# A change to a kernel

A Trainium2 kernel in raw Bass. Each change is traced through the code before it is run; then its result is given, and at the end why.

## The inputs

From the reference program:

~~~python
kernel_name = 'mk_prb_d1_jaxref_r4_0e6463'
~~~

The reference program's inputs, by name, type and shape:

~~~text
L0_attn_x: float32 [4, 2048, 256]
L0_attn_Wq: float32 [256, 256]
L0_attn_Wk: float32 [256, 256]
L0_attn_Wv: float32 [256, 256]
L0_attn_Wo: float32 [256, 256]
L0_ffn_w_gate: float32 [704, 256]
L0_ffn_w_up: float32 [704, 256]
L0_ffn_w_down: float32 [256, 704]
~~~

## The kernel

This version passes the check below. Parts that the changes do not touch are left out, as marked.

~~~python
from contextlib import ExitStack
import numpy as np
import concourse.bass as bass
from concourse import mybir
from concourse.bass import ds
ALU = mybir.AluOpType
ACT = mybir.ActivationFunctionType
F32 = mybir.dt.float32
I32 = mybir.dt.int32
BF16 = mybir.dt.bfloat16
AX = mybir.AxisListType
P = 128
BATCH, SEQ, DIM, HEADS, INNER = 4, 2048, 256, 16, 704
HEAD = DIM // HEADS
KT = DIM // P
GROUP = 512
GT = GROUP // P
TILES = BATCH * SEQ // P
GROUPS = BATCH * SEQ // GROUP
HG = 4
HGS = HEADS // HG
GU = 2 * INNER
IT = -(-INNER // P)
FP4_BLOCK = 16
FP4_DOWN = 1.0 - 2.0 ** -21
LN_EPS = 1e-5
MASK = -3.0e38
PARTS = 3
TERMS_Q = (0, 1, 2, 0, 1, 0)
TERMS_K = (0, 0, 0, 1, 1, 2)
TERMS = len(TERMS_Q)
ROWS = TERMS * HEAD
ROWS_M = ROWS + PARTS
VW = 2 * HEAD
QB = SEQ // GROUP
KB = SEQ // P
ITERS = HGS * BATCH
OUTW = HG * HEAD
OT = GT * OUTW
LEAD = 0.48
class Chain:
    def __init__(self, eng, sem):
        self.eng, self.sem, self.base, self.n = eng, sem, 0, 0
    def enter(self, base):
        self.base, self.n = base, 0
    def __call__(self, ins):
        self.n += 1
        ins.then_inc(self.sem, 1)
        self.eng.wait_ge(self.sem, self.base + self.n)
def await_on(sp, passed, sem, value):
    sp.wait_ge(sem, value)
    sp.sem_inc(passed, 1)
def fp4(nc, link, src, out, amax, scale, inv, scaled, magic):
    shape = [src.shape[0], src.shape[1] // FP4_BLOCK, FP4_BLOCK]
    def blocks(ap):
        return ap.rearrange("p (n b) -> p n b", b=FP4_BLOCK)
    def spread(ap):
        return ap.unsqueeze(2).broadcast_to(shape)
    link(nc.vector.tensor_reduce(amax, blocks(src), AX.X, ALU.max, apply_absolute_value=True))
    nc.vector.tensor_scalar(scale, amax, 1.0 / 6.0, 1e-12, ALU.mult, ALU.max)
    link(nc.vector.tensor_scalar(inv, amax, 1.0 / (6.0 * FP4_DOWN), 1e-12 / FP4_DOWN, ALU.mult, ALU.max))
    link(nc.vector.reciprocal(inv, inv))
    link(nc.vector.tensor_tensor(blocks(scaled), blocks(src), spread(inv), ALU.mult))
    link(nc.vector.tensor_scalar(magic.bitcast(I32), scaled.bitcast(I32), 0x7FFFFFFF, None, ALU.bitwise_and))
    link(nc.vector.tensor_scalar(magic, magic, 1.25, 2.0 ** 22, ALU.max, ALU.mult))
    link(nc.vector.tensor_tensor(scaled, scaled, magic, ALU.add))
    link(nc.vector.tensor_tensor(scaled, scaled, magic, ALU.subtract))
    return nc.vector.tensor_tensor(blocks(out), blocks(scaled), spread(scale), ALU.mult)
FP4_LINKS = 8
def norm_ffn_qkv(nc, d, x_all, woT, identf):
    with ExitStack() as ctx:
        def sb(name, shape, dtype=F32):
            return ctx.enter_context(nc.sbuf_tensor(name, shape, dtype))
        def sem(name):
            return ctx.enter_context(nc.semaphore(name))
        gu = ctx.enter_context(nc.psum_tensor("gu", [P, 2, 3 * 512], F32))
        misc = ctx.enter_context(nc.psum_tensor("misc", [P, 2, 512], F32))
# ... lines 78 to 80 left out
        stats = sb("stats", [P, TILES, 6])
        mean = sb("mean", [P, TILES])
        std = sb("std", [P, TILES])
        var = sb("var", [P, TILES])
        rstd = sb("rstd", [P, TILES])
        nmr = sb("nmr", [P, TILES])
        xn = sb("xn", [P, GT, DIM])
        xq = sb("xq", [P, GT, DIM])
        xT = sb("xT", [P, 2 * KT, GROUP])
        silu = sb("silu", [P, 2, INNER])
        hid = sb("hid", [P, INNER])
        hq = sb("hq", [P, 2, IT * P])
        hT = sb("hT", [P, 2, IT, P])
        amax = sb("amax", [P, INNER // FP4_BLOCK])
        scale = sb("scale", [P, INNER // FP4_BLOCK])
        inv = sb("inv", [P, INNER // FP4_BLOCK])
        scaled = sb("scaled", [P, INNER])
        magic = sb("magic", [P, INNER])
        raw = sb("raw", [P, 4, GROUP])
        turned = sb("turned", [P, 4, GROUP])
# ... lines 101 to 103 left out
        wd_raw = sb("wd_raw", [P, KT, INNER])
# ... lines 105 to 109 left out
        dve_chain = sem("dve_chain")
        pool_chain = sem("pool_chain")
        w_quantised = sem("w_quantised")
        w_turned = sem("w_turned")
        w_taken = [sem("w_taken0"), sem("w_taken1")]
        var_ready = sem("var_ready")
        std_ready = sem("std_ready")
        ln_ready = sem("ln_ready")
        xn_ready = sem("xn_ready")
# ... lines 119 to 136 left out
        block = ctx.enter_context(nc.Block())
        HALF = GT // 2
        ahead = [("x", 0), ("x", 1)] + [("qk", f) for f in range(4)]
        lead = [(*job, 0) for job in ahead] + [("v", 0, 0)]
        def jobs(more):
            now = [("xq", 0), ("xq", 1), ("gu", 0), ("gu", 1), ("v", 1), ("v", 2), ("h0", 0), ("h1", 0), ("gu", 2),
                   ("down", 0), ("h0", 1), ("h1", 1), ("gu", 3), ("down", 1), ("h0", 2), ("h1", 2), ("v", 3)]
            early, late = ([(*job, 1) for job in part if more] for part in (ahead[:4], ahead[4:]))
            return ([(*job, 0) for job in now] + early + [("down", 2, 0)] + late + [("h0", 3, 0), ("h1", 3, 0)]
                    + [("v", 0, 1)] * more + [("down", 3, 0)])
        def numbered(step):
            return {job: n for n, job in enumerate(job for job in step if job[0] != "gu")}
        LEAD = len(lead)
        job_no = {None: numbered(lead), True: numbered(jobs(True)), False: numbered(jobs(False))}
        BANK_JOBS = len(job_no[True]) // 2
        assert len(job_no[True]) % 2 == 0
        def bank_use(g, more, job):
            n = job_no[more][job]
            if more is None:
                return n % 2, n // 2
            return (LEAD + n) % 2, g * BANK_JOBS + (LEAD + n) // 2
        w_jobs = [("gu", k, r) for k in range(KT) for r in (0, 4, 8)] + [("down", i, 0) for i in (0, 2, 4, 5)]
        def wait_full(eng, g, more, job):
            bank, uses = bank_use(g, more, job)
            eng.wait_ge(bank_full[bank], uses + 1)
        def wait_taken(eng, g, more, job):
            bank, uses = bank_use(g, more, job)
            eng.wait_ge(bank_free[bank], uses + 2)
        @block.sync
        def _(sp):
            sp.dma_start(wgu_raw, d["w_gu"].rearrange("(r p) k -> p r k", p=P)).then_inc(w_loaded, 16)
            sp.dma_start(wd_raw[:], d["w_down"].rearrange("(r p) k -> p r k", p=P)).then_inc(w_loaded, 16)
            sp.dma_start(identf[:], d["identf"]).then_inc(w_loaded, 16)
            sp.dma_start(wqkvT[:], d["wqkvT"].rearrange("(t p) n -> p t n", p=P)).then_inc(w_loaded, 16)
            sp.dma_start(woT[:], d["woT"].rearrange("(t p) n -> p t n", p=P)).then_inc(w_loaded, 16)
            xr = d["x"].rearrange("(t p) k -> p t k", p=P)
            for g in range(GROUPS):
                sp.dma_start(x_all[:, g * GT:(g + 1) * GT, :], xr[:, g * GT:(g + 1) * GT, :]).then_inc(x_loaded, 16)
            def group(g, more):
                await_on(sp, sp_passed, rope_ready, g + 1)
                sp.dma_start(cs[:, 0, :], d["cos"][:, ds(g * GROUP, GROUP)]).then_inc(cs_loaded, 16)
                sp.dma_start(cs[:, 1, :], d["sin"][:, ds(g * GROUP, GROUP)]).then_inc(cs_loaded, 16)
                for p, (ready, start) in enumerate(((part1_ready, 0), (part2_ready, 0), (part3_ready, 1))):
                    await_on(sp, sp_passed, ready, g + 1 + start)
                    for half in range(2):
                        for f in range(4):
                            dst = d["qkp"][p, f // 2, 2 * (f % 2) + half, ds(g, 1)].rearrange("a r c -> (a r) c")
                            sp.dma_start(dst, parts[64 * half:64 * half + 64, p, f, :]).then_inc(parts_stored, 16)
                for t in (GT - 2, GT - 1):
                    wait_taken(sp, g, more, ("v", t, 0))
                    sp.sem_inc(sp_passed, 1)
                sp.dma_start(d["vscr"][:, ds(g, 1)].rearrange("h g p c -> p (h g) c"),
                             vt[:].rearrange("p h t a b -> p h (t a b)")).then_inc(v_stored, 16)
# ... lines 190 to 195 left out
        def _(pe):
            pe.wait_ge(w_loaded, 5 * 16)
            for n, (kind, a, r0) in enumerate(w_jobs):
                if n >= 2:
                    pe.wait_ge(w_taken[n % 2], n // 2)
                pe.wait_ge(w_quantised, 1 if kind == "gu" else 2)
                if kind == "gu":
                    for r in range(r0, min(r0 + 4, GU // P)):
# ... lines 204 to 211 left out
                mm.then_inc(w_turned, 1)
            pe.wait_ge(w_taken[0], len(w_jobs) // 2)
            pe.wait_ge(w_taken[1], len(w_jobs) // 2)
            pe.wait_ge(pads_set, 2)
            def job(g, more, kind, t, ahead):
                group = ahead if g is None else g + ahead
                if kind == "gu":
                    wait_taken(pe, g, more, ("xq", t // HALF, 0))
                    pe.wait_ge(gu_free, group * GT + t + 1)
                    for c0 in range(0, GU, 512):
                        w = min(512, GU - c0)
                        for k in range(KT):
                            mm = nc.tensor.matmul(gu[:, t % 2, c0:c0 + w], xT[:, KT + k, t * P:(t + 1) * P],
                                                  wguT[:, k, c0:c0 + w], start=(k == 0), stop=(k == KT - 1))
                    mm.then_inc(gu_full, 1)
                    return
                b, uses = bank_use(g, more, (kind, t, ahead))
                bank = misc[:, b, :]
                if kind == "x":
                    pe.wait_ge(xn_ready, group * GT + HALF * (t + 1))
                elif kind == "xq":
                    pe.wait_ge(xq_ready, group * 2 + t + 1)
                elif kind == "qk" and t == 0:
                    wait_taken(pe, g, more, ("x", 0, ahead))
                    wait_taken(pe, g, more, ("x", 1, ahead))
                elif kind == "h0":
                    pe.wait_ge(hq_ready, group * GT + t + 1)
                elif kind == "down":
                    wait_taken(pe, g, more, ("h0", t, 0))
                    wait_taken(pe, g, more, ("h1", t, 0))
                pe.wait_ge(bank_free[b], uses + 1)
                if kind in ("x", "xq"):
                    for c in range(KT * HALF):
                        src = (xn if kind == "x" else xq)[:, t * HALF + c % HALF, (c // HALF) * P:(c // HALF + 1) * P]
                        mm = nc.tensor.transpose(bank[:, c * P:(c + 1) * P], src, identf[:])
                elif kind == "qk":
                    for k in range(KT):
                        mm = nc.tensor.matmul(bank, wqkvT[:, k, t * P:(t + 1) * P], xT[:, k, :],
                                              start=(k == 0), stop=(k == KT - 1))
                elif kind == "v":
                    for k in range(KT):
                        mm = nc.tensor.matmul(bank[:, 0:DIM], xT[:, k, t * P:(t + 1) * P],
                                              wqkvT[:, k, 2 * DIM:3 * DIM], start=(k == 0), stop=(k == KT - 1))
                elif kind in ("h0", "h1"):
                    for i in range(4) if kind == "h0" else range(4, IT):
                        mm = nc.tensor.transpose(bank[:, (i % 4) * P:(i % 4 + 1) * P],
                                                 hq[:, t % 2, i * P:(i + 1) * P], identf[:])
                else:
                    for i in range(IT):
                        mm = nc.tensor.matmul(bank[:, 0:DIM], hT[:, t % 2, i, :], wdT[:, i, :],
                                              start=(i == 0), stop=(i == IT - 1))
                mm.then_inc(bank_full[b], 1)
            for kind, t, ahead in lead:
                job(None, None, kind, t, ahead)
            with pe.Fori(0, GROUPS - 1) as g:
                for kind, t, ahead in jobs(True):
                    job(g, True, kind, t, ahead)
            for kind, t, ahead in jobs(False):
                job(GROUPS - 1, False, kind, t, ahead)
        @block.scalar
        def _(act):
            for n, (kind, a, r0) in enumerate(w_jobs):
                act.wait_ge(w_turned, n + 1)
                if kind == "gu":
                    w = min(4, GU // P - r0) * P
# ... lines 277 to 280 left out
                else:
                    w = min(P, INNER - a * P)
                    nc.scalar.copy(wdT[0:w, a, :], misc[0:w, n % 2, 0:DIM]).then_inc(w_taken[n % 2], 1)
            act.wait_ge(var_ready, 1)
            nc.scalar.activation(std[:], var[:], ACT.Sqrt).then_inc(std_ready, 1)
            def norm(g, t):
                nc.scalar.activation(xn[:, t, :], x_all[:, ds(g * GT + t, 1), :].rearrange("p a b -> p (a b)"),
                                     ACT.Identity, scale=rstd[:, ds(g * GT + t, 1)],
                                     bias=nmr[:, ds(g * GT + t, 1)]).then_inc(xn_ready, 1)
            act.wait_ge(ln_ready, 1)
            for t in range(GT):
                norm(0, t)
            def take(g, more, kind, t, ahead):
                group = ahead if g is None else g + ahead
                bank = misc[:, bank_use(g, more, (kind, t, ahead))[0], :]
                wait_full(act, g, more, (kind, t, ahead))
                if kind in ("x", "xq"):
                    k0 = 0 if kind == "x" else KT
                    dst = xT[:, k0:k0 + KT, t * HALF * P:(t + 1) * HALF * P]
                    src = bank.rearrange("p (k c) -> p k c", c=HALF * P)
                elif kind == "qk":
                    if t == 0:
                        act.wait_ge(rest_ready, group + 1)
                    dst, src = raw[:, t, :], bank
                elif kind == "v":
                    if t == 0:
                        act.wait_ge(v_stored, group * 16 + 1)
                    dst = vt[:, :, t, :, 0:HEAD]
                    src = bank[:, 0:DIM].rearrange("p (g h e) -> p g h e", g=HGS, h=HG)
                elif kind == "h0":
                    dst, src = hT[:, t % 2, 0:4, :], bank.rearrange("p (k c) -> p k c", c=P)
                else:
                    dst = hT[:, t % 2, 4:IT, :]
                    src = bank[:, 0:(IT - 4) * P].rearrange("p (k c) -> p k c", c=P)
                nc.scalar.copy(dst, src).then_inc(bank_free[bank_use(g, more, (kind, t, ahead))[0]], 1)
            def group(g, more):
                for kind, t, ahead in jobs(more):
                    if kind == "gu":
                        act.wait_ge(gu_full, g * GT + t + 1)
                        nc.scalar.activation(silu[:, t % 2, :], gu[:, t % 2, 0:INNER], ACT.Silu).then_inc(silu_ready, 1)
                        if t == 1 and more:
                            for u in range(GT):
                                norm(g + 1, u)
                        if t == 2:
                            act.wait_ge(rope_ready, g + 2)
                            act.wait_ge(parts_stored, g * (PARTS * 8 * 16) + 1)
                            nc.scalar.copy(parts[:, 0, :, :], raw[:]).then_inc(part1_ready, 1)
                        if t == 3:
                            act.wait_ge(rest_ready, g + 2)
                            nc.scalar.copy(parts[:, 1, :, :], turned[:]).then_inc(part2_ready, 1)
                    elif kind != "down":
                        take(g, more, kind, t, ahead)
            for kind, t, ahead in lead:
                take(None, None, kind, t, ahead)
            with act.Fori(0, GROUPS - 1) as g:
                group(g, True)
            group(GROUPS - 1, False)
        @block.gpsimd
        def _(pool):
# ... lines 340 to 344 left out
            with pool.Fori(0, GROUPS) as g:
                pool.wait_ge(turn_ready, g + 1)
                pool.wait_ge(cs_loaded, g * 32 + 32)
                nc.gpsimd.tensor_tensor(raw[:], raw[:], cs[:, 0, :].unsqueeze(1).broadcast_to(wide),
                                        ALU.mult).then_inc(pool_chain, 1)
                nc.gpsimd.tensor_tensor(turned[:], turned[:], cs[:, 1, :].unsqueeze(1).broadcast_to(wide),
                                        ALU.mult).then_inc(pool_chain, 1)
                pool.wait_ge(pool_chain, g * 2 + 2)
                nc.gpsimd.tensor_tensor(raw[:], raw[:], turned[:], ALU.add).then_inc(rope_ready, 1)
                pool.wait_ge(part1_ready, g + 1)
                nc.gpsimd.tensor_tensor(turned[:], raw[:], parts[:, 0, :, :], ALU.subtract).then_inc(rest_ready, 1)
                pool.wait_ge(part2_ready, g + 1)
                nc.gpsimd.tensor_tensor(parts[:, 2, :, :], turned[:], parts[:, 1, :, :],
                                        ALU.subtract).then_inc(part3_ready, 1)
        @block.vector
        def _(dve):
            link = Chain(dve, dve_chain)
            nc.vector.memset(wdT[64:P, IT - 1, :], 0.0)
            nc.vector.memset(hq[:, :, INNER:IT * P], 0.0).then_inc(pads_set, 1)
            dve.wait_ge(w_loaded, 5 * 16)
            wide = wgu_raw.rearrange("p r k -> p (r k)")
            for c in range(0, GU // P * DIM, INNER):
                b = INNER // FP4_BLOCK
                last = fp4(nc, link, wide[:, c:c + INNER], wide[:, c:c + INNER], amax[:, 0:b], scale[:, 0:b],
                           inv[:, 0:b], scaled[:, 0:INNER], magic[:, 0:INNER])
                if c < GU // P * DIM - INNER:
                    link(last)
            last.then_inc(w_quantised, 1)
            dve.wait_ge(w_quantised, 1)
            for k in range(KT):
                last = fp4(nc, link, wd_raw[:, k, :], wd_raw[:, k, :], amax[:, 0:b], scale[:, 0:b],
                           inv[:, 0:b], scaled[:, 0:INNER], magic[:, 0:INNER])
                if k < KT - 1:
                    link(last)
            last.then_inc(w_quantised, 1)
            dve.wait_ge(w_quantised, 2)
            dve.wait_ge(x_loaded, GROUPS * 16)
            for t in range(TILES):
                last = nc.vector.bn_stats(stats[:, t, :], x_all[:, t, :])
            link(last)
            even, odd = stats[:, :, 0:3], stats[:, :, 3:6]
            nc.vector.tensor_tensor(mean[:], even[:, :, 1], odd[:, :, 1], ALU.add)
            nc.vector.tensor_tensor(std[:], even[:, :, 1], odd[:, :, 1], ALU.subtract)
            link(nc.vector.tensor_tensor(var[:], even[:, :, 2], odd[:, :, 2], ALU.add))
            nc.vector.tensor_scalar(mean[:], mean[:], 0.5, None, ALU.mult)
            nc.vector.tensor_scalar(var[:], var[:], 1.0 / DIM, LN_EPS, ALU.mult, ALU.add)
            link(nc.vector.scalar_tensor_tensor(out=std[:], in0=std[:], scalar=0.25, in1=std[:],
                                                op0=ALU.mult, op1=ALU.mult))
            nc.vector.tensor_tensor(var[:], var[:], std[:], ALU.add).then_inc(var_ready, 1)
            dve.wait_ge(std_ready, 1)
            link(nc.vector.reciprocal(rstd[:], std[:]))
            link(nc.vector.tensor_tensor(nmr[:], rstd[:], rstd[:], ALU.mult))
            link(nc.vector.tensor_tensor(nmr[:], nmr[:], var[:], ALU.mult))
            link(nc.vector.tensor_scalar(nmr[:], nmr[:], -0.5, 1.5, ALU.mult, ALU.add))
            link(nc.vector.tensor_tensor(rstd[:], rstd[:], nmr[:], ALU.mult))
            nc.vector.scalar_tensor_tensor(out=nmr[:], in0=mean[:], scalar=-1.0, in1=rstd[:],
                                           op0=ALU.mult, op1=ALU.mult).then_inc(ln_ready, 1)
            before = link.n
            def quantise_x(g, half, before=None):
                dve.wait_ge(xn_ready, g * GT + HALF * (half + 1))
                if before is not None:
                    wait_full(dve, before, True, ("xq", half, 0))
                w = HALF * DIM
                b = w // FP4_BLOCK
                src, dst = (a[:, half * HALF:(half + 1) * HALF, :].rearrange("p t k -> p (t k)") for a in (xn, xq))
                fp4(nc, link, src, dst, amax[:, 0:b], scale[:, 0:b], inv[:, 0:b], scaled[:, 0:w],
                    magic[:, 0:w]).then_inc(xq_ready, 1)
            def turn(g, before):
                more, ahead = (None, 0) if before is None else (True, 1)
                wait_taken(dve, before, more, ("qk", 2, ahead))
                wait_taken(dve, before, more, ("qk", 3, ahead))
                dve.wait_ge(part3_ready, g + 1)
                nc.vector.memset(idle[:], 0.0)
                nc.vector.stream_shuffle(turned[:].rearrange("p a b -> p (a b)"), raw[:].rearrange("p a b -> p (a b)"),
                                         [i ^ (HEAD // 2) for i in range(32)]).then_inc(turn_ready, 1)
            def hidden(g, more, t):
                dve.wait_ge(silu_ready, g * GT + t + 1)
                nc.vector.tensor_tensor(hid[:], silu[:, t % 2, :], gu[:, t % 2, INNER:GU], ALU.mult).then_inc(gu_free, 1)
                dve.wait_ge(gu_free, g * GT + t + 3)
                if t >= 2:
                    wait_full(dve, g, more, ("h1", t - 2, 0))
                b = INNER // FP4_BLOCK
                fp4(nc, link, hid[:], hq[:, t % 2, 0:INNER], amax[:, 0:b], scale[:, 0:b], inv[:, 0:b],
                    scaled[:, 0:INNER], magic[:, 0:INNER]).then_inc(hq_ready, 1)
            def add_down(g, more, t):
                b, _ = bank_use(g, more, ("down", t, 0))
                wait_full(dve, g, more, ("down", t, 0))
                xt = x_all[:, ds(g * GT + t, 1), :].rearrange("p a b -> p (a b)")
                nc.vector.tensor_tensor(xt, misc[:, b, 0:DIM], xt, ALU.add).then_inc(bank_free[b], 1)
            quantise_x(0, 0)
            quantise_x(0, 1)
            turn(0, None)
            first = link.n
            per_group = FP4_LINKS * (GT + 2)
            def group(g, more):
                link.enter(g * per_group + first)
                hidden(g, more, 0)
                hidden(g, more, 1)
                add_down(g, more, 0)
                hidden(g, more, 2)
                add_down(g, more, 1)
                hidden(g, more, 3)
                if more:
                    quantise_x(g + 1, 0, g)
                add_down(g, more, 2)
                if more:
                    quantise_x(g + 1, 1, g)
                    turn(g + 1, g)
                add_down(g, more, 3)
                assert link.n == (per_group if more else per_group - 2 * FP4_LINKS)
# ... lines 455 to 457 left out
def attention_plan():
    tiles, n = [], 0
# ... lines 460 to 468 left out
                n += 1
        tiles.append(("top", qb))
    def cost(e):
        return e[6] * e[7] + 64 if e[0] == "tile" else 0
    all_cost, first, spent = sum(cost(e) for e in tiles), 0, 0
    while spent < LEAD * all_cost:
        spent += cost(tiles[first])
        first += 1
    events, rows, since = [], [], 0
    for t in [(*t, 0) for t in tiles[first:]] + [(*t, 1) for t in tiles[:first]]:
        events.append(t)
        since += 1
        if t[0] == "top":
            rows += [("row", t[1], j, t[2]) for j in range(GT)]
            since = 0
        elif rows and since >= 3:
            events.append(rows.pop(0))
    assert not rows
    steps = [(qb, kb, kb - 4 * qb if kb >= 4 * qb else None) for qb in range(QB) for kb in range(4 * qb + 4)]
    weight = [GT if j is None else GT - j for _, _, j in steps]
    total, done = sum(weight), 0
    plan, at, spent, due = [], 0, 0, {}
    for n, (qb, kb, j) in enumerate(steps):
        units = [[("scores", HG * n + h, n, qb, kb, j)] for h in range(HG)]
        if n:
            units.append([("weigh", n - 1, *steps[n - 1])])
        if kb == 0 and n:
            due[n + 1] = ("out", qb - 1)
        if n in due:
            units[-1].append(due[n])
        for u, unit in enumerate(units):
            plan += unit
            upto = all_cost * (done + weight[n] * (u + 1) / len(units)) / total
            while at < len(events) - 6 and spent + cost(events[at]) / 2 <= upto:
                spent += cost(events[at])
                plan.append(events[at])
                at += 1
        done += weight[n]
    plan += events[at:at + 3] + [("weigh", n, *steps[n])] + events[at + 3:] + [("out", QB - 1)]
    for qb in range(QB):
        start = next(n for n, e in enumerate(plan) if e[0] == "scores" and e[3] == qb)
        assert all(n < start for n, e in enumerate(plan) if e[0] == "row" and e[1] == qb and e[3] == 0)
    return plan, len(steps), sum(t[0] == "tile" for t in tiles)
def slot_free(it, n, per_iteration, slots):
    if n >= slots:
        return it * per_iteration + n + 1
    last = max(m for m in range(per_iteration - slots, per_iteration) if m % slots == n)
    return it * per_iteration + last - per_iteration + 1 + slots
def attention(nc, d, identf):
    plan, STEPS, MAX_TILES = attention_plan()
    assert MAX_TILES % 2 == 0
    HEAD_STEPS = HG * STEPS
    SCORE_SLOTS, TILE_SLOTS, PROB_SLOTS = 3, 3, 2 * HG
    ROW_JOBS = QB * GT
    ROWS_AHEAD = sum(e[0] == "row" and e[-1] for e in plan)
# ... lines 524 to 527 left out
    with ExitStack() as ctx:
        def sb(name, shape, dtype=F32):
            return ctx.enter_context(nc.sbuf_tensor(name, shape, dtype))
        def sem(name):
            return ctx.enter_context(nc.semaphore(name))
        score = ctx.enter_context(nc.psum_tensor("score", [P, SCORE_SLOTS, GROUP], F32))
        acc = ctx.enter_context(nc.psum_tensor("acc", [P, GROUP], F32))
        tile = ctx.enter_context(nc.psum_tensor("tile", [P, TILE_SLOTS, GROUP], F32))
        side = ctx.enter_context(nc.psum_tensor("side", [P, GROUP], F32))
# ... lines 537 to 540 left out
        top = sb("top", [P, GT, HG, QB])
# ... lines 542 to 574 left out
            def stack(buf, which, terms, it, c, loaded):
                for n, part in enumerate(terms):
                    src = d["qkp"][part, which].rearrange("h g r c -> (h g) r c")[ds(it * QB + c, 1)]
                    sp.dma_start(buf[n * HEAD:(n + 1) * HEAD, :, c * GROUP:(c + 1) * GROUP],
                                 src.rearrange("a (h e) c -> e (a h) c", e=HEAD)).then_inc(loaded, 16)
            def v_load(par, it):
                src = d["vscr"].rearrange("h g p c -> (h g) p c")[ds(it * QB, QB)]
                sp.dma_start(vs[par][:].rearrange("p g t h e -> p g (t h e)"),
                             src.rearrange("g p c -> p g c")).then_inc(v_loaded[par], 16)
# ... lines 584 to 588 left out
            def store(it, qb):
                await_on(sp, sp_passed, out_ready, it * QB + qb + 2)
                dst = d["oscr"].rearrange("h g p c -> (h g) p c")[ds(it * QB + qb, 1)]
                sp.dma_start(dst.rearrange("a p c -> (a p) c"),
                             ot[:, qb % 2].rearrange("p t e -> p (t e)")).then_inc(out_stored[qb % 2], 16)
# ... lines 594 to 619 left out
        def _(pe):
            pe.wait_ge(consts_ready, 4)
            def max_tile(it, i, par, e):
                _, n, qb, j, c, h0, heads, width, _ = e
                if first_tile[qb] == n:
                    pe.wait_ge(q_loaded[par][qb], i * (TERMS * 16) + TERMS * 16)
                    pe.wait_ge(k_loaded[par][qb], i * (TERMS * 16) + TERMS * 16)
                pe.wait_ge(tile_taken, slot_free(it, n, MAX_TILES, TILE_SLOTS))
                q0, k0 = (GT * qb + j) * P, c * GROUP
                for h in range(heads):
                    mm = nc.tensor.matmul(tile[:, n % TILE_SLOTS, h * width:(h + 1) * width],
                                          qs[par][0:ROWS, h0 + h, q0:q0 + P], ks[par][0:ROWS, h0 + h, k0:k0 + width],
                                          start=(h == 0), stop=True, skip_group_check=True)
                mm.then_inc(tile_full, 1)
            def side_free(it, before):
                if before[0] == "row":
                    pe.wait_ge(row_taken, (it + before[3]) * ROW_JOBS + GT * before[1] + before[2] + 1)
                else:
                    pe.wait_ge(acc_taken, it * QB + before[1] + 2)
                    pe.wait_ge(out_ready, it * QB + before[1] + 2)
            def max_row(it, qb, j):
                pe.wait_ge(top_ready, it * QB + qb + 1)
                for h in range(HG):
                    mm = nc.tensor.matmul(side[ROWS:ROWS_M, h * P:(h + 1) * P], top_parts[:, qb, j * HG + h, :],
                                          identb[:], start=True, stop=True)
                mm.then_inc(row_full, 1)
            def scores(it, par, e):
# ... lines 647 to 660 left out
                mm.then_inc(scores_ready, 1)
            def weigh(it, i, par, e):
                _, n, qb, kb, j = e
                if n == 0:
# ... lines 665 to 674 left out
            def out_turn(it, qb):
                pe.wait_ge(acc_taken, it * QB + qb + 2)
                for t in range(GT):
                    mm = nc.tensor.transpose(side[:, t * P:(t + 1) * P], acc_sb[:, t * P:(t + 1) * P], identf[:])
                mm.then_inc(out_full, 1)
# ... lines 680 to 713 left out
            def exponentials(it, e):
                _, k, n, qb, kb, j = e
                width = GROUP if j is None else GROUP - j * P
                if k % HG == 0:
                    act.wait_ge(pv_done, it * STEPS + n + 1)
                act.wait_ge(scores_ready, it * HEAD_STEPS + k + 1)
                nc.scalar.activation(prob[:, k % PROB_SLOTS, 0:width], score[:, k % SCORE_SLOTS, 0:width],
                                     ACT.Exp, scale=HEAD ** -0.5).then_inc(probs_ready, 1)
            def take_acc(it, e):
                act.wait_ge(pv_done, it * STEPS + e[1] + 1 + 2)
                nc.scalar.copy(acc_sb[:], acc[:]).then_inc(acc_taken, 1)
            def take_row(it, par, qb, j):
                act.wait_ge(row_full, it * ROW_JOBS + GT * qb + j + 1)
                q0 = (GT * qb + j) * P
                nc.scalar.copy(qs[par][ROWS:ROWS_M, :, q0:q0 + P],
                               side[ROWS:ROWS_M, :].rearrange("p (h q) -> p h q", h=HG)).then_inc(row_taken, 1)
# ... lines 730 to 732 left out
            def iteration(it, par, more):
                for e in plan:
                    if e[0] == "scores":
                        exponentials(it, e)
                    elif e[0] == "weigh" and e[1] == last_step[e[2]]:
                        take_acc(it, e)
                    elif e[0] == "row" and (more or not e[-1]):
                        take_row(it + e[-1], (par + e[-1]) % 2, e[1], e[2])
# ... lines 741 to 746 left out
        def _(pool):
            for s, n in ((probs_ready, SCORE_SLOTS), (pv_done, 2), (acc_taken, 1), (tile_taken, TILE_SLOTS),
                         (out_ready, 1), (out_stored[0], 1), (out_stored[1], 1)):
                pool.sem_inc(s, n)
            for par in range(2):
                nc.gpsimd.memset(ks[par][ROWS:P, :, :], 1.0).then_inc(consts_ready, 1)
        @block.vector
        def _(dve):
            link = Chain(dve, dve_links)
            TOP_LINKS, OUT_LINKS = 4 * QB, QB
# ... lines 757 to 773 left out
            def maxima(it, qb):
                dve.wait_ge(tile_taken, it * MAX_TILES + last_tile[qb] + 1 + TILE_SLOTS)
                part = top_parts[:, qb]
                link(nc.vector.tensor_reduce(topm[:], top[:, :, :, 0:qb + 1].rearrange("p j h c -> p (j h) c"),
                                             AX.X, ALU.max, negate=True))
                link(nc.vector.tensor_copy(part[:, :, 0], topm[:]))
                link(nc.vector.tensor_tensor(rest[:], topm[:], part[:, :, 0], ALU.subtract))
                link(nc.vector.tensor_copy(part[:, :, 1], rest[:]))
                nc.vector.tensor_tensor(part[:, :, 2], rest[:], part[:, :, 1], ALU.subtract).then_inc(top_ready, 1)
            def normalise(it, qb):
                dve.wait_ge(out_full, it * QB + qb + 1)
                sums = side[:].rearrange("p (t e) -> p t e", e=VW)
                link(nc.vector.reciprocal(recip[:], sums[:, :, HEAD]))
                dve.wait_ge(out_stored[qb % 2], it * (QB // 2 * 16) + qb // 2 * 16 + 1)
                nc.vector.tensor_tensor(ot[:, qb % 2], sums[:, :, 0:HEAD],
                                        recip[:].unsqueeze(2).broadcast_to([P, GT * HG, HEAD]),
                                        ALU.mult).then_inc(out_ready, 1)
# ... lines 791 to 796 left out
            def iteration(it, more):
                link.enter(it * (TOP_LINKS + OUT_LINKS) + links_ahead)
                for e in plan:
                    if e[0] == "out":
                        normalise(it, e[1])
                    elif e[0] == "tile" and (more or not e[-1]):
                        reduce_tile(it + e[-1], e)
                    elif e[0] == "top" and (more or not e[-1]):
                        maxima(it + e[-1], e[1])
                assert link.n == OUT_LINKS + TOP_LINKS - links_ahead * (not more)
# ... lines 807 to 811 left out
def out_projection(nc, d, x_all, woT, identf, out):
    PAIR = 2 * GT
    with ExitStack() as ctx:
        def sb(name, shape, dtype=F32):
            return ctx.enter_context(nc.sbuf_tensor(name, shape, dtype))
        def sem(name):
            return ctx.enter_context(nc.semaphore(name))
        turned = ctx.enter_context(nc.psum_tensor("o_turned", [P, 2, 512], F32))
        prod = ctx.enter_context(nc.psum_tensor("o_prod", [P, 2, 512], F32))
# ... lines 821 to 834 left out
            def load(g, par):
                for h in range(HGS):
                    src = d["oscr"][h, ds(g, 1)].rearrange("a p (t e) -> p (a t) e", e=OUTW)
                    sp.dma_start(att[par][:, :, h * OUTW:(h + 1) * OUTW], src).then_inc(att_loaded[par], 16)
            load(0, 0)
            load(1, 1)
            def pair(i, more):
                for par in range(2):
                    if more:
                        await_on(sp, sp_passed, turn_full, i * PAIR + GT * (par + 1) + 2)
                        load(i * 2 + 2 + par, par)
                    await_on(sp, sp_passed, prod_taken, i * PAIR + GT * (par + 1) + 2)
                    sp.dma_start(rows[ds(i * 2 + par, 1)].rearrange("a p t k -> p (a t) k"), y[par][:]
                                 ).then_inc(y_stored[par], 16)
# ... lines 849 to 855 left out
            def turn(i, t):
                par = t // GT
                if t % GT == 0:
                    pe.wait_ge(att_loaded[par], i * (16 * HGS) + 16 * HGS)
                pe.wait_ge(turn_taken, i * PAIR + t + 1)
                for k in range(KT):
                    mm = nc.tensor.transpose(turned[:, t % 2, k * P:(k + 1) * P],
                                             att[par][:, t % GT, k * P:(k + 1) * P], identf[:])
                mm.then_inc(turn_full, 1)
            def project(i, t):
                pe.wait_ge(turn_taken, i * PAIR + t + 1 + 2)
                pe.wait_ge(prod_taken, i * PAIR + t + 1)
                for k in range(KT):
                    mm = nc.tensor.matmul(prod[:, t % 2, 0:DIM], attT[:, t % 2, k * P:(k + 1) * P], woT[:, k, :],
                                          start=(k == 0), stop=(k == KT - 1))
                mm.then_inc(prod_full, 1)
# ... lines 872 to 878 left out
        def _(act):
            with act.Fori(0, GROUPS // 2) as i:
                for t in range(PAIR):
                    act.wait_ge(turn_full, i * PAIR + t + 1 + 2)
                    act.wait_ge(prod_full, i * PAIR + t + 1)
                    nc.scalar.copy(attT[:, t % 2, :], turned[:, t % 2, 0:DIM]).then_inc(turn_taken, 1)
        @block.gpsimd
        def _(pool):
            for s, n in ((turn_full, 2), (turn_taken, 2), (prod_full, 2), (prod_taken, 2), (y_stored[0], 1),
                         (y_stored[1], 1)):
                pool.sem_inc(s, n)
        @block.vector
        def _(dve):
            with dve.Fori(0, GROUPS // 2) as i:
                for t in range(PAIR):
                    par = t // GT
                    if t % GT == 0:
                        dve.wait_ge(y_stored[par], i * 16 + 1)
                    dve.wait_ge(prod_full, i * PAIR + t + 1 + 2)
                    nc.vector.tensor_tensor(y[par][:, t % GT, :], prod[:, t % 2, 0:DIM],
                                            x_all[:, ds(i * PAIR + t, 1), :].rearrange("p a b -> p (a b)"),
                                            ALU.add).then_inc(prod_taken, 1)
def program(nc, d, out):
    d["qkp"] = nc.dram_tensor("qkp", [PARTS, 2, HGS, GROUPS, OUTW, GROUP], BF16).ap()
    d["vscr"] = nc.dram_tensor("vscr", [HGS, GROUPS, P, GT * HG * VW], F32).ap()
    d["oscr"] = nc.dram_tensor("oscr", [HGS, GROUPS, P, OT], F32).ap()
    with nc.sbuf_tensor("x_all", [P, TILES, DIM], F32) as x_all, nc.sbuf_tensor("woT_sb", [P, KT, DIM], F32) as woT, \
            nc.sbuf_tensor("identf_sb", [P, P], F32) as identf:
        norm_ffn_qkv(nc, d, x_all, woT, identf)
        attention(nc, d, identf)
        out_projection(nc, d, x_all, woT, identf, out)
def constants():
    half = HEAD // 2
    inv_freq = (1.0 / np.float32(10000.0) ** (np.arange(half, dtype=np.float32) / np.float32(half))).astype(np.float32)
    angle = (np.arange(SEQ, dtype=np.float32)[:, None] * inv_freq[None, :]).astype(np.float32)
    dim = np.arange(P) % HEAD
    cos = np.cos(angle).astype(np.float32).T[dim % half]
    sin = np.sin(angle).astype(np.float32).T[dim % half] * np.where(dim < half, -1, 1).astype(np.float32)[:, None]
    row, col = np.indices((P, P))
    mask = np.concatenate([np.zeros((P, GROUP - P)), np.where(col <= row, 0.0, MASK)], axis=1).astype(np.float32)
    return {"cos": np.tile(cos, (1, BATCH)), "sin": np.tile(sin, (1, BATCH)).astype(np.float32), "mask": mask,
            "identf": np.eye(P, dtype=np.float32)}
def kernel(L0_attn_x, L0_attn_Wq, L0_attn_Wk, L0_attn_Wv, L0_attn_Wo, L0_ffn_w_gate, L0_ffn_w_up, L0_ffn_w_down):
# ... lines 922 to 933 left out
    d = {k: nc.dram_tensor(f"in_{k}", v.shape, mybir.dt.from_np(v.dtype), kind="ExternalInput").ap()
         for k, v in a.items()}
    out = nc.dram_tensor("out", (BATCH * SEQ, DIM), F32, kind="ExternalOutput").ap()
# ... lines 937 to 940 left out
~~~

## The check

Each version is built for the chip and then run in the instruction-level simulator with its race detector on. The run must end, and the outputs must be finite and agree with the reference within bounds. A version can fail by a data race, a semaphore race, a deadlock, NaN or inf, wrong values, a read of memory that it has not written, or a refusal by the build. The simulator fills memory that was never written with NaN and refuses most reads of bytes that still belong to an earlier tile.

## Change 1, to the kernel above

~~~diff
--- before.py
+++ after.py
@@ -91,9 +91,9 @@
         hid = sb("hid", [P, INNER])
         hq = sb("hq", [P, 2, IT * P])
         hT = sb("hT", [P, 2, IT, P])
-        amax = sb("amax", [P, INNER // FP4_BLOCK])
-        scale = sb("scale", [P, INNER // FP4_BLOCK])
-        inv = sb("inv", [P, INNER // FP4_BLOCK])
+        amax = sb("amax", [P, KT * INNER // FP4_BLOCK])
+        scale = sb("scale", [P, KT * INNER // FP4_BLOCK])
+        inv = sb("inv", [P, KT * INNER // FP4_BLOCK])
         scaled = sb("scaled", [P, INNER])
         magic = sb("magic", [P, INNER])
         raw = sb("raw", [P, 4, GROUP])
@@ -137,13 +137,13 @@
         block = ctx.enter_context(nc.Block())
         HALF = GT // 2
         ahead = [("x", 0), ("x", 1)] + [("qk", f) for f in range(4)]
-        lead = [(*job, 0) for job in ahead] + [("v", 0, 0)]
+        lead = [(*job, 0) for job in ahead] + [("v", 0, 0), ("xq", 0, 0), ("xq", 1, 0)]
         def jobs(more):
-            now = [("xq", 0), ("xq", 1), ("gu", 0), ("gu", 1), ("v", 1), ("v", 2), ("h0", 0), ("h1", 0), ("gu", 2),
+            now = [("gu", 0), ("gu", 1), ("v", 1), ("v", 2), ("h0", 0), ("h1", 0), ("gu", 2),
                    ("down", 0), ("h0", 1), ("h1", 1), ("gu", 3), ("down", 1), ("h0", 2), ("h1", 2), ("v", 3)]
             early, late = ([(*job, 1) for job in part if more] for part in (ahead[:4], ahead[4:]))
             return ([(*job, 0) for job in now] + early + [("down", 2, 0)] + late + [("h0", 3, 0), ("h1", 3, 0)]
-                    + [("v", 0, 1)] * more + [("down", 3, 0)])
+                    + [("v", 0, 1)] * more + [("down", 3, 0)] + [("xq", 0, 1), ("xq", 1, 1)] * more)
         def numbered(step):
             return {job: n for n, job in enumerate(job for job in step if job[0] != "gu")}
         LEAD = len(lead)
@@ -216,7 +216,7 @@
             def job(g, more, kind, t, ahead):
                 group = ahead if g is None else g + ahead
                 if kind == "gu":
-                    wait_taken(pe, g, more, ("xq", t // HALF, 0))
+                    wait_taken(pe, g - 1, True, ("xq", t // HALF, 1))
                     pe.wait_ge(gu_free, group * GT + t + 1)
                     for c0 in range(0, GU, 512):
                         w = min(512, GU - c0)
@@ -281,12 +281,14 @@
                 else:
                     w = min(P, INNER - a * P)
                     nc.scalar.copy(wdT[0:w, a, :], misc[0:w, n % 2, 0:DIM]).then_inc(w_taken[n % 2], 1)
-            act.wait_ge(var_ready, 1)
-            nc.scalar.activation(std[:], var[:], ACT.Sqrt).then_inc(std_ready, 1)
             def norm(g, t):
                 nc.scalar.activation(xn[:, t, :], x_all[:, ds(g * GT + t, 1), :].rearrange("p a b -> p (a b)"),
                                      ACT.Identity, scale=rstd[:, ds(g * GT + t, 1)],
                                      bias=nmr[:, ds(g * GT + t, 1)]).then_inc(xn_ready, 1)
+            def deviation(tiles, done):
+                act.wait_ge(var_ready, done)
+                nc.scalar.activation(std[:, tiles], var[:, tiles], ACT.Sqrt).then_inc(std_ready, 1)
+            deviation(slice(0, GT), 1)
             act.wait_ge(ln_ready, 1)
             for t in range(GT):
                 norm(0, t)
@@ -332,6 +334,7 @@
                         take(g, more, kind, t, ahead)
             for kind, t, ahead in lead:
                 take(None, None, kind, t, ahead)
+            deviation(slice(GT, TILES), 2)
             with act.Fori(0, GROUPS - 1) as g:
                 group(g, True)
             group(GROUPS - 1, False)
@@ -362,48 +365,48 @@
             nc.vector.memset(wdT[64:P, IT - 1, :], 0.0)
             nc.vector.memset(hq[:, :, INNER:IT * P], 0.0).then_inc(pads_set, 1)
             dve.wait_ge(w_loaded, 5 * 16)
+            b = KT * INNER // FP4_BLOCK
+            room = [a.rearrange("p a b -> p (a b)")[:, 0:KT * INNER] for a in (raw, turned)]
             wide = wgu_raw.rearrange("p r k -> p (r k)")
-            for c in range(0, GU // P * DIM, INNER):
-                b = INNER // FP4_BLOCK
-                last = fp4(nc, link, wide[:, c:c + INNER], wide[:, c:c + INNER], amax[:, 0:b], scale[:, 0:b],
-                           inv[:, 0:b], scaled[:, 0:INNER], magic[:, 0:INNER])
-                if c < GU // P * DIM - INNER:
+            pieces = [wide[:, c:c + KT * INNER] for c in range(0, GU // P * DIM, KT * INNER)]
+            assert len(pieces) * KT * INNER == GU // P * DIM
+            for piece in pieces:
+                last = fp4(nc, link, piece, piece, amax[:, 0:b], scale[:, 0:b], inv[:, 0:b], *room)
+                if piece is not pieces[-1]:
                     link(last)
             last.then_inc(w_quantised, 1)
             dve.wait_ge(w_quantised, 1)
-            for k in range(KT):
-                last = fp4(nc, link, wd_raw[:, k, :], wd_raw[:, k, :], amax[:, 0:b], scale[:, 0:b],
-                           inv[:, 0:b], scaled[:, 0:INNER], magic[:, 0:INNER])
-                if k < KT - 1:
-                    link(last)
-            last.then_inc(w_quantised, 1)
+            piece = wd_raw[:].rearrange("p k i -> p (k i)")
+            fp4(nc, link, piece, piece, amax[:, 0:b], scale[:, 0:b], inv[:, 0:b], *room).then_inc(w_quantised, 1)
             dve.wait_ge(w_quantised, 2)
+            def statistics(tiles, done):
+                at = slice(tiles.start, tiles.stop)
+                for t in tiles:
+                    last = nc.vector.bn_stats(stats[:, t, :], x_all[:, t, :])
+                link(last)
+                even, odd = stats[:, at, 0:3], stats[:, at, 3:6]
+                m, sd, v, r, n = (a[:, at] for a in (mean, std, var, rstd, nmr))
+                nc.vector.tensor_tensor(m, even[:, :, 1], odd[:, :, 1], ALU.add)
+                nc.vector.tensor_tensor(sd, even[:, :, 1], odd[:, :, 1], ALU.subtract)
+                link(nc.vector.tensor_tensor(v, even[:, :, 2], odd[:, :, 2], ALU.add))
+                nc.vector.tensor_scalar(m, m, 0.5, None, ALU.mult)
+                nc.vector.tensor_scalar(v, v, 1.0 / DIM, LN_EPS, ALU.mult, ALU.add)
+                link(nc.vector.scalar_tensor_tensor(out=sd, in0=sd, scalar=0.25, in1=sd, op0=ALU.mult, op1=ALU.mult))
+                nc.vector.tensor_tensor(v, v, sd, ALU.add).then_inc(var_ready, 1)
+                dve.wait_ge(std_ready, done)
+                link(nc.vector.reciprocal(r, sd))
+                link(nc.vector.tensor_tensor(n, r, r, ALU.mult))
+                link(nc.vector.tensor_tensor(n, n, v, ALU.mult))
+                link(nc.vector.tensor_scalar(n, n, -0.5, 1.5, ALU.mult, ALU.add))
+                link(nc.vector.tensor_tensor(r, r, n, ALU.mult))
+                nc.vector.scalar_tensor_tensor(out=n, in0=m, scalar=-1.0, in1=r, op0=ALU.mult,
+                                               op1=ALU.mult).then_inc(ln_ready, 1)
             dve.wait_ge(x_loaded, GROUPS * 16)
-            for t in range(TILES):
-                last = nc.vector.bn_stats(stats[:, t, :], x_all[:, t, :])
-            link(last)
-            even, odd = stats[:, :, 0:3], stats[:, :, 3:6]
-            nc.vector.tensor_tensor(mean[:], even[:, :, 1], odd[:, :, 1], ALU.add)
-            nc.vector.tensor_tensor(std[:], even[:, :, 1], odd[:, :, 1], ALU.subtract)
-            link(nc.vector.tensor_tensor(var[:], even[:, :, 2], odd[:, :, 2], ALU.add))
-            nc.vector.tensor_scalar(mean[:], mean[:], 0.5, None, ALU.mult)
-            nc.vector.tensor_scalar(var[:], var[:], 1.0 / DIM, LN_EPS, ALU.mult, ALU.add)
-            link(nc.vector.scalar_tensor_tensor(out=std[:], in0=std[:], scalar=0.25, in1=std[:],
-                                                op0=ALU.mult, op1=ALU.mult))
-            nc.vector.tensor_tensor(var[:], var[:], std[:], ALU.add).then_inc(var_ready, 1)
-            dve.wait_ge(std_ready, 1)
-            link(nc.vector.reciprocal(rstd[:], std[:]))
-            link(nc.vector.tensor_tensor(nmr[:], rstd[:], rstd[:], ALU.mult))
-            link(nc.vector.tensor_tensor(nmr[:], nmr[:], var[:], ALU.mult))
-            link(nc.vector.tensor_scalar(nmr[:], nmr[:], -0.5, 1.5, ALU.mult, ALU.add))
-            link(nc.vector.tensor_tensor(rstd[:], rstd[:], nmr[:], ALU.mult))
-            nc.vector.scalar_tensor_tensor(out=nmr[:], in0=mean[:], scalar=-1.0, in1=rstd[:],
-                                           op0=ALU.mult, op1=ALU.mult).then_inc(ln_ready, 1)
-            before = link.n
+            statistics(range(0, GT), 1)
             def quantise_x(g, half, before=None):
                 dve.wait_ge(xn_ready, g * GT + HALF * (half + 1))
                 if before is not None:
-                    wait_full(dve, before, True, ("xq", half, 0))
+                    wait_full(dve, before - 1, True, ("xq", half, 1))
                 w = HALF * DIM
                 b = w // FP4_BLOCK
                 src, dst = (a[:, half * HALF:(half + 1) * HALF, :].rearrange("p t k -> p (t k)") for a in (xn, xq))
@@ -434,6 +437,7 @@
             quantise_x(0, 0)
             quantise_x(0, 1)
             turn(0, None)
+            statistics(range(GT, TILES), 2)
             first = link.n
             per_group = FP4_LINKS * (GT + 2)
             def group(g, more):
~~~

### Trace

1. The diff, hunk by hunk.
 - `amax`, `scale`, `inv` grow from 44 to 88 columns.
 - `lead` gains `("xq", 0, 0)` and `("xq", 1, 0)`. `now` loses them, and `("xq", 0, 1), ("xq", 1, 1)` are appended when `more`. This touches the numbering of the two `misc` banks, `bank_full` and `bank_free`.
 - PE's gu job waits on `(g - 1, True, ("xq", t // HALF, 1))`.
 - ACT's Sqrt becomes `deviation(tiles, done)`, run for tiles 0..3 before `norm(0, t)` and for tiles 4..63 after the lead takes. It touches `std`, `var`, `var_ready` and `std_ready`.
 - DVE quantises the weights in 1408-column pieces, with `raw` and `turned` as scratch.
 - DVE's layer-norm block becomes `statistics(tiles, done)`, called for tiles 0..3 and, after `turn(0, None)`, for tiles 4..63. It touches `mean`, `std`, `var`, `rstd`, `nmr` and `ln_ready`.
 - `quantise_x` waits on the xq job of `before - 1`.

2. Space. Growth is 3 x 44 x 4 = 528 bytes per partition. The full total cannot be formed from the printed lines, and the growth is small.

3. Bank numbering. The lead now has 9 jobs. `jobs(True)` without gu has 11 + 4 + 1 + 2 + 2 + 1 + 1 + 2 = 24, so `BANK_JOBS` is 12 and the parity assertion holds. Lead jobs n = 0..8 take bank 0 uses 0..4 and bank 1 uses 0..3. The first in-group job, `("v", 1, 0)`, has n = 0: bank 9 % 2 = 1, use 4. That continues the sequence without a gap. In `jobs(False)` the first 11 numbers are the same, then down2 = 11, h03 = 12, h13 = 13, down3 = 14, in issue order.

4. Does the `g - 1` wait name the right job at g = 0? `("xq", 0, 1)` has n = 22: bank 31 % 2 = 1, uses -12 + 15 = 3. The lead's xq0 has n = 7: bank 1, use 3. `("xq", 1, 1)` has n = 23: bank 0, uses -12 + 16 = 4, and the lead's n = 8 is bank 0, use 4. The thresholds on `bank_free` are 5 and 6. At g = 3 the first is 2*12 + 15 + 2 = 41, the take made at the end of iteration 2. At g = 7 the arguments are `(6, True)`, the last loop iteration. All match.

5. Overwrite of `xT[:, KT:]`. ACT's take of `("xq", 0, 1)` writes it for group g+1 while gu of group g reads it. ACT has already executed `act.wait_ge(gu_full, g * GT + t + 1)` with t = 3, so all four gu products of the group are complete.

6. Overwrite of `xq` and `xn`. `quantise_x(g+1, half, g)` waits for `bank_full` of group g's transpose, which at g = 0 and half 0 is bank 1 >= 4, the lead's n = 7. `norm(g+1, u)` overwrites `xn`, read by `quantise_x(g, ...)`. The chain `xq_ready` to PE to `bank_full` to ACT's xq take of group g ends before that iteration starts.

7. Can the tail deadlock? PE's xq1 (n = 23, bank 0) needs down3 (n = 21) to be taken by `add_down(g, more, 3)`. DVE reaches it after `quantise_x(g + 1, 1, g)` and `turn(g + 1, g)`. `turn` needs the qk2 and qk3 takes (n = 16, 17) and `part3_ready`, fed by Pool from ACT's copies at gu 2 and gu 3. None of these needs xq1. The order is acyclic.

8. Weight pieces. 11 * 256 = 2816 = 2 x 1408, so the assertion holds, and 1408 / 16 = 88 = `b`. `raw` and `turned` hold 2048 columns each, so 1408 fits. ACT first writes `raw` in the qk take, after `ln_ready` 1, which DVE reaches after `dve.wait_ge(w_quantised, 2)`. The scratch use is therefore finished. What `wgu_raw` is backed by is in lines left out. `fp4` links every internal step but the last, and the last is closed by `link(last)` or the `w_quantised` wait.

9. `Chain` counts. The second `statistics` call lies before `first = link.n`, so the base of group 0 includes its links. The `per_group` assertion is unaffected.

10. First layer-norm half. ACT: `deviation(slice(0, GT), 1)` waits `var_ready` 1. DVE waits `std_ready` 1 and then increments `ln_ready` to 1. ACT executes `act.wait_ge(ln_ready, 1)` and runs `norm(0, 0..3)`, reading `rstd` and `nmr` columns 0..3, exactly those written.

11. Second half. DVE after `turn(0, None)` computes `v` for columns 4..63 and raises `var_ready` to 2. ACT's `deviation(slice(GT, TILES), 2)` writes `std[:, 4:64]` and raises `std_ready` to 2. DVE then does `reciprocal(r, sd)`, four further linked operations, and the final write of `nmr` with `.then_inc(ln_ready, 1)`, giving 2. Who waits for `ln_ready` 2? The old code filled all 64 columns before the single `ln_ready` increment, so `act.wait_ge(ln_ready, 1)` covered every later norm. In the new code that wait covers columns 0..3 only.

12. First read of columns 4..7. In `group(0, True)` ACT does gu 0: `wait_ge(gu_full, 1)`, Silu; then gu 1: `wait_ge(gu_full, 2)`, Silu; then `norm(g + 1, u)`, reading `rstd[:, 4..7]` and `nmr[:, 4..7]`. Does another path supply the order? `gu_full` comes from PE. PE's gu 0 and gu 1 wait on the lead's xq takes and on `gu_free` >= 1 and >= 2. DVE's `dve.wait_ge(gu_free, g * GT + t + 3)` right after its first own increment implies a starting value of 2, so neither PE wait needs `hidden(0)`. The xq takes depend on `quantise_x(0, 0)` and `quantise_x(0, 1)`, both before the second `statistics`. `std_ready` runs from ACT to DVE, the wrong way. No edge leads from DVE's writes of `rstd[:, 4:64]` and `nmr[:, 4:64]` to these ACT reads.

13. Timing does not supply an edge. DVE's six small operations may well finish while PE does the gu products and ACT two Silus, so the values can be right. The Trainium skill's architecture page says engines run in parallel and are ordered only by semaphores, so the pair stays unordered.

14. Later groups: `norm(2, u)` at g = 1 follows ACT's takes of group-0 h0 jobs, which depend on `hq_ready` from DVE's `hidden(0)`, issued after the statistics with linked steps between. The exposed read is group 1's norm alone.

15. Weighing. Numbering, buffer reuse and deadlock close. The unordered `rstd`/`nmr` accesses for tiles 4..7 do not, and a race detector should report them where it tracks semaphore order. A read of unwritten columns needs ACT to run ahead, which is less likely. A lesser risk is `a.rearrange` called directly on `raw` and `turned`, where other lines slice first; nothing printed settles it. The forecast is a data race between DVE's second statistics pass and ACT's `norm(1, u)`.

Verdict before the run: it fails with a data race (chance of passing: 6 in 100).

### Result

The version failed with a data race.

~~~text
RaceCondition: Single-core race (core 0)
READ(rstd) without proper synchronization with prior op WRITE(rstd) which is DVE instruction #139, but this READ is only synchronized with DVE instructions through #138.
Prior Instruction I-1208 : DVE Reciprocal wait:S[std_ready]>=2 out=[dt.float32@rstd_set+4:[[64, 128], [1, 60]]] in=[dt.float32@std_set+4:[[64, 128], [1, 60]]]  update:S[dve_chain]++1
Current Instruction I-791 : ACT Activation out=[dt.float32@xn_set:[[1024, 128], [1, 256]]] in=[dt.float32@x_all_set:R[Activation_tmp_783][[16384, 128], [1, 256]], dt.float32@nmr_set:R[Activation_tmp_787][[64, 128], [1, 1]], dt.float32@rstd_set:R[Activation_tmp_789][[64, 128], [1, 1]], 0] func=ActivationFunctionType.Identity  update:S[xn_ready]++1
~~~

## Trying a fix

Steps 11 and 12 found this: the second `reciprocal`, I-1208, writes `rstd` columns 4..63 while ACT's I-791 in `norm(g + 1, u)` has no edge from it. ACT must wait for `ln_ready` 2, which also covers `nmr`; one wait before the loop serves all later norms.

~~~diff
--- before.py
+++ after.py
@@ -336,4 +336,5 @@
                 take(None, None, kind, t, ahead)
             deviation(slice(GT, TILES), 2)
+            act.wait_ge(ln_ready, 2)
             with act.Fori(0, GROUPS - 1) as g:
                 group(g, True)
~~~

`ln_ready` reaches 2 only with the last write of `nmr`, after every linked `rstd` write, so both reads become ordered. No cycle appears: DVE needs the lead's qk takes, initial `part3_ready` and `std_ready` 2, all supplied before the new wait. No space or count changes. The remaining risk is a later fault that this stop hid, in the moved xq jobs or in left-out lines. Chance of passing: 88 in 100.

The patched version passed the check.

The pass confirms that the added wait closes the race and that the run ends with values within bounds; the patched version was not run on a chip. The patch cures the fault. It also holds back group 0's first two Silus, which read neither array; a wait just before `norm(g + 1, u)` would leave them free. Group 0's first take follows that norm in ACT's order, so it waits either way. The initial `part3_ready` count in the forecast is likely, since it rests on left-out lines.

## Why change 1 failed

The deciding rule is from the Trainium skill's "Architecture — The Big Picture": engines run in parallel and only semaphores order them. Before the change, the single `ln_ready` increment followed all 64 columns, so `act.wait_ge(ln_ready, 1)` protected every norm. A chip lacks the order too: the norms of tiles 4..7 could read `rstd` and `nmr` columns that are not yet written or not yet final. Wrong values are possible, not certain (not run).

The trace in hindsight. The forecast before the first run was right, by the real cause. Steps 11 and 12 decided it.

Step 4 is false at "At g = 7 the arguments are `(6, True)`, the last loop iteration". `GROUPS` is 8192 / 512 = 16, so the loop's last index is 14 and the final group, g = 15, waits on `(14, True)`. The bank arithmetic is unaffected: 24 jobs, `BANK_JOBS` 12, thresholds 5, 6 and 41 recount correctly.

Step 8 is too broad where it says that `fp4` links every internal step but the last. The `tensor_scalar` that writes `scale` has no link of its own. Linked steps follow it before the final multiplication reads `scale`, and the original kernel calls the same function. Step 12 is loose where it says that PE's gu 0 and gu 1 wait on the lead's xq takes. With `t // HALF` equal to 0 both waits name the first xq job only. The missing edge is unaffected.

The doubt over `a.rearrange` on `raw` and `turned` was settled for the build once simulation was reached. The patched version's pass is consistent with the space estimate of step 2, the absence of a deadlock argued in step 7 and the use of `wgu_raw`, whose backing is in left-out lines. It tests these together, not each alone.

To carry over. When a computation with one completion increment is split into an early part and a late part, list every reader on other engines and check that each one touching the late part is ordered after its last write, by a wait for the second increment or by another chain of waits, as in step 14. A wait on an intermediate result, such as `var_ready` 2 here, does not cover the writes after it.
